# A change to a kernel

A Trainium2 kernel in raw Bass. Each change is traced through the code before it is run; then its result is given, and at the end why.

## The inputs

From the reference program:

~~~python
kernel_name = 'mk_hybrid_d2_jaxref_r8_174a96'
~~~

The reference program's inputs, by name, type and shape:

~~~text
L0_attn_a_x: float32 [2, 1024, 128]
L0_attn_a_Wq: float32 [1024, 128]
L0_attn_a_Wk: float32 [256, 128]
L0_attn_a_Wv: float32 [256, 128]
L0_attn_a_Wo: float32 [128, 1024]
L0_attn_a_qA: float32 [8, 128]
L0_attn_a_qB: float32 [1024, 8]
L0_attn_a_kA: float32 [8, 128]
L0_attn_a_kB: float32 [256, 8]
L0_attn_a_vA: float32 [8, 128]
L0_attn_a_vB: float32 [256, 8]
L0_attn_a_oA: float32 [8, 1024]
L0_attn_a_oB: float32 [128, 8]
L0_attn_b_Wq: float32 [128, 128]
L0_attn_b_bq: float32 [128]
L0_attn_b_Wk: float32 [128, 128]
L0_attn_b_bk: float32 [128]
L0_attn_b_Wv: float32 [128, 128]
L0_attn_b_bv: float32 [128]
L0_attn_b_Wo: float32 [128, 128]
L0_attn_b_bo: float32 [128]
L0_ffn_gate_query: float32 [16, 128]
L0_ffn_log_temp: float32 []
L0_ffn_w1: float32 [16, 128, 512]
L0_ffn_b1: float32 [16, 512]
L0_ffn_w2: float32 [16, 512, 128]
L0_ffn_b2: float32 [16, 128]
L1_attn_a_Wq: float32 [128, 128]
L1_attn_a_Wk: float32 [128, 128]
L1_attn_a_Wv: float32 [128, 128]
L1_attn_a_Wo: float32 [128, 128]
L1_attn_b_time_decay: float32 [128]
L1_attn_b_time_first: float32 [128]
L1_attn_b_time_mix_k: float32 [1, 1, 128]
L1_attn_b_time_mix_v: float32 [1, 1, 128]
L1_attn_b_time_mix_r: float32 [1, 1, 128]
L1_attn_b_W_key: float32 [128, 128]
L1_attn_b_W_value: float32 [128, 128]
L1_attn_b_W_receptance: float32 [128, 128]
L1_attn_b_W_output: float32 [128, 128]
L1_ffn_ln1_w: float32 [128]
L1_ffn_c_attn_w: float32 [128, 384]
L1_ffn_c_proj_w: float32 [128, 128]
L1_ffn_ln2_w: float32 [128]
L1_ffn_router_w: float32 [128, 8]
L1_ffn_w1: float32 [128, 2048]
L1_ffn_w2: float32 [2048, 128]
~~~

## The kernel

This version passes the check below. Parts that the changes do not touch are left out, as marked.

~~~python
from contextlib import ExitStack, contextmanager
import concourse.bass as bass
from concourse import mybir
import numpy as np
F32 = mybir.dt.float32
U32 = mybir.dt.uint32
BF16 = mybir.dt.bfloat16
F32R = mybir.dt.float32r
ALU = mybir.AluOpType
ACT = mybir.ActivationFunctionType
AX = mybir.AxisListType.X
P = 128
B, T = 2, 1024
NT = T // P
TT = B * NT
N = B * T
HALF = 512
MASKED = -1.0e30
NQ, NKV, HD, RANK = 16, 4, 64, 8
# ... lines 20 to 32 left out
    def sb(self, name, shape, dt=F32):
        self.names[name] = self.names.get(name, 0) + 1
        if self.names[name] > 1:
            name = f"{name}_{self.names[name]}"
        return self.ctx.enter_context(self.nc.sbuf_tensor(name, shape, dt))
# ... lines 38 to 43 left out
    S.nc.multi_engine_barrier(list(S.nc.engines), sems_to_clear=range(min(nums), max(nums) + 1))
# ... lines 45 to 56 left out
def load(S, pairs):
    with phase(S, 1) as (block, (landed,)):
        @block.sync
        def _(sp):
            for dst, src in pairs:
                sp.dma_start(dst, src).then_inc(landed, 16)
            sp.wait_ge(landed, 16 * len(pairs))
def layer_norm(S, src, wcol=None):
    with phase(S, 6) as (block, (dve_done, var_ready, std_ready, xn_ready, tp_ready, tp_read)):
        @block.vector
        def _(dve):
# ... lines 68 to 77 left out
            for t in range(TT):
                dve.tensor_scalar(S.XN[:, t, :], src[:, t, :], S.mv[:, t, 0:1], S.rstd[:, t:t + 1],
                                  ALU.subtract, ALU.mult).then_inc(xn_ready, 1)
# ... lines 81 to 90 left out
        def _(act):
            act.wait_ge(var_ready, 1)
            act.activation(S.rstd[:], S.rstd[:], ACT.Sqrt).then_inc(std_ready, 1)
            for g in range(TT // 4):
                act.wait_ge(tp_ready, g + 1)
                act.activation(S.XTf[:, g * HALF:(g + 1) * HALF], S.PS[:, g % 2, :], ACT.Copy,
                               scale=1.0 if wcol is None else wcol).then_inc(tp_read, 1)
class Unit:
    def __init__(self, chains, dst, bias=None, add_scale=None, rows=P, func=None, scale=None,
                 row_bias=None):
        self.chains, self.dst, self.bias, self.add_scale, self.rows = chains, dst, bias, add_scale, rows
        self.func, self.scale, self.row_bias = func, scale, row_bias
def products(S, units):
    on_dve = [u.add_scale is not None or u.row_bias is not None or (n % 2 == 0 and u.func is None) for n, u in enumerate(units)]
    before = [sum(on_dve[:n + 1]) for n in range(len(units))]
    def used(u):
        return max(sl.stop for sl, _ in u.chains)
    with phase(S, 3) as (block, (bank_ready, dve_read, act_read)):
        @block.tensor
        def _(pe):
            for n, u in enumerate(units):
# ... lines 112 to 116 left out
                for sl, chain in u.chains:
                    for i, (lhsT, rhs) in enumerate(chain):
# ... lines 119 to 121 left out
        def _(dve):
            for n, u in enumerate(units):
# ... lines 124 to 127 left out
                if u.add_scale is not None:
                    dve.scalar_tensor_tensor(u.dst, bank, u.add_scale, u.dst, ALU.mult, ALU.add).then_inc(dve_read, 1)
                elif u.row_bias is not None:
                    dve.tensor_tensor(u.dst.rearrange("p (t c) -> p t c", c=P), bank.rearrange("p (t c) -> p t c", c=P),
                                      u.row_bias.unsqueeze(1).to_broadcast([P, HALF // P, P]), ALU.add).then_inc(dve_read, 1)
                elif u.scale is not None:
                    dve.tensor_scalar(u.dst, bank, u.scale, None, ALU.mult).then_inc(dve_read, 1)
                elif u.bias is not None:
                    dve.tensor_scalar(u.dst, bank, u.bias, None, ALU.add).then_inc(dve_read, 1)
                else:
                    dve.tensor_copy(u.dst, bank).then_inc(dve_read, 1)
        @block.scalar
        def _(act):
            for n, u in enumerate(units):
# ... lines 142 to 145 left out
                act.activation(u.dst, bank, u.func or (ACT.Identity if u.bias is not None else ACT.Copy),
                               bias=u.bias if u.bias is not None else 0.0,
                               scale=u.scale if u.scale is not None else 1.0).then_inc(act_read, 1)
def channel_units(S, w, dst, src=None, bias=None, func=None, scale=None):
    src = S.XTf if src is None else src
    return [Unit([(slice(0, HALF), [(w, src[:, n * HALF:(n + 1) * HALF])])], dst[:, n * HALF:(n + 1) * HALF],
                 bias=bias, func=func, scale=scale) for n in range(N // HALF)]
def token_units(S, w, dst, src=None, add_scale=None, bias=None):
    src = S.XTf if src is None else src
    units = []
    for g in range(TT // 4):
        chains = [(slice(k * P, (k + 1) * P), [(src[:, (4 * g + k) * P:(4 * g + k + 1) * P], w)]) for k in range(4)]
        units.append(Unit(chains, dst[:, 4 * g:4 * g + 4, :].rearrange("p t c -> p (t c)"), add_scale=add_scale,
                          row_bias=bias))
    return units
def units_of(nk):
    out = []
    for side in range(2):
        js = range(4 * side, 4 * side + 4)
        for kt in range(nk(js[-1])):
            out.append((side, kt, P * next(n for n, j in enumerate(js) if nk(j) > kt)))
    return out
def row_groups(nk):
    if nk(NT - 1) == 1:
        return [(0, 1, 2, 3), (4, 5, 6, 7)]
    return [(j,) for pair in zip(range(NT - 1, 3, -1), range(4)) for j in pair]
def schedule(nh, nk, lead, group, row_sums, after):
    units, groups = units_of(nk), row_groups(nk)
    L = max(len(units), 5)
    behind = (2 * L + 4 if len(groups) < NT else L + L // 2 + 1) if lead else 0
    at = [[] for _ in range(nh * L + behind + 12)]
    if lead:
        for h in range(nh):
# ... lines 179 to 183 left out
            at[spot + (2 if row_sums else 0)].append(("parts", h, 0))
            at[h * L + (L if len(groups) < NT else L + 2)].append(("turn", h, 0))
    for h in range(nh):
        g0 = h * L + behind
        for u, (side, kt, c0) in enumerate(units):
# ... lines 189 to 197 left out
def attention(S, F, nh, nk, tri, use_max):
# ... lines 199 to 201 left out
    BUFS, BUFP = 4, S.Pt.shape[1]
    with phase(S, 26) as (block, sems):
# ... lines 204 to 212 left out
        def wait_part(eng, U, every, usual, signals):
            who = maker(U, every, usual)
            eng.wait_ge(signals[who], sum(maker(V, every, usual) == who for V in range(U + 1)))
# ... lines 216 to 219 left out
        def lo_part(eng, U, c0, done):
# ... lines 221 to 225 left out
            eng.tensor_tensor(S.Pl[:, b, c0:HALF], S.Pt[:, b, c0:HALF], S.Ph[:, b, c0:HALF].bitcast(F32),
                              ALU.subtract).then_inc(done, 1)
        banks = (4, 5) if lead else (0, 1, 2, 3, 4, 5)
        turns = [e for events in at for e in events if e[0] in ("rows", "turn", "spread")]
        turn_of = {e: m for m, e in enumerate(turns)}
# ... lines 231 to 236 left out
        def _(sp):
            def load_c(h):
                sp.wait_ge(c_copied, h + 1)
                if h >= BUFS:
                    sp.wait_ge(cols_ready, (h - BUFS + 1) * nu)
                    if F.row_sums:
                        sp.wait_ge(spread_done, 2 * (h - BUFS + 1))
                for i, rows in enumerate(F.c_rows(h)):
                    sp.dma_start(rows, S.ct[24 * i:24 * (i + 1), h % 2, :]).then_inc(c_loaded[h % BUFS], 16)
            def load_head(h):
                if not F.n_load:
                    return
                if h >= BUFS:
                    sp.wait_ge(cols_ready, (h - BUFS + 1) * nu)
                F.load(sp, h, loaded[h % BUFS])
# ... lines 252 to 277 left out
        def _(pe):
# ... lines 279 to 292 left out
            for events in at:
                for what, h, i in events:
                    if what == "rows":
# ... lines 296 to 298 left out
                        for n, j in enumerate(groups[i]):
# ... lines 300 to 309 left out
                    elif what == "turn":
                        rows_free((what, h, i))
                        pe.wait_ge(c_split, h + 1)
                        pe.transpose(c_psum(h), S.cs[:, h % 2, 0:F.parts_rows // NT, :].rearrange("p a j -> p (a j)"),
# ... lines 314 to 338 left out
                    elif what == "values_hi":
# ... lines 340 to 346 left out
                        if whole(U):
                            pe.wait_ge(exp_done, U + 1)
                            pe.matmul(out, F.v_tile(h, kt).bitcast(F32), S.Pt[:, U % BUFP, c0:HALF], start=start,
                                      stop=(h + 1) % F.group == 0 and kt == nk(4 * side + 3) - 1,
                                      skip_group_check=True).then_inc(pv_done, 1)
                        else:
                            hi_made(pe, U)
                            pe.matmul(out, F.v_tile(h, kt), S.Ph[:, U % BUFP, c0:HALF], start=start, stop=False,
                                      skip_group_check=True)
                    elif what == "values_lo" and not whole(h * nu + i):
# ... lines 357 to 359 left out
                        pe.matmul(PS[0:F.m, 6 + side, c0:HALF], F.v_tile(h, kt), S.Pl[:, U % BUFP, c0:HALF],
# ... lines 361 to 363 left out
        def _(dve):
            own = Chain(dve, split_done)
            def three_parts(x, out, last):
                own.link(dve.tensor_copy(out[:, 0, :], x))
                own.link(dve.tensor_tensor(x, x, out[:, 0, :], ALU.subtract))
                own.link(dve.tensor_copy(out[:, 1, :], x))
                own.link(dve.tensor_tensor(x, x, out[:, 1, :], ALU.subtract))
# ... lines 371 to 373 left out
            for events in at:
                for what, h, i in events:
# ... lines 376 to 382 left out
                    elif what == "parts":
# ... lines 384 to 395 left out
                    elif what == "split":
                        U, c0 = h * nu + i, units[i][2]
                        if maker(U, F.hi_every, "act") == "dve":
# ... lines 399 to 401 left out
                            dve.tensor_copy(S.Ph[:, U % BUFP, c0:HALF], S.Pt[:, U % BUFP, c0:HALF]).then_inc(hi_dve, 1)
                        if maker(U, F.lo_every, "pool") == "dve":
                            lo_part(dve, U, c0, lo_dve)
                    elif what == "divide":
                        dve.wait_ge(pv_done, h * nu + last_unit(units, i) + 1)
                        if F.row_sums:
                            dve.wait_ge(spread_done, 2 * h + i + 1)
                            F.divide(dve, h, i, div_step, divided, rows_bank(("spread", h, i), HALF))
                        else:
                            F.divide(dve, h, i, div_step, divided)
        @block.scalar
        def _(act):
            for events in at:
                for what, h, i in events:
                    if what == "cols":
                        side, kt, c0 = units[i]
                        U = h * nu + i
                        act.wait_ge(cols_ready, U + 1)
                        if U >= BUFP:
                            act.wait_ge(pv_done, U - BUFP + 1)
                        b, bank = U % BUFP, PS[:, banks[U % len(banks)], c0:HALF]
                        if maker(U, F.hi_every, "act") == "act":
                            act.activation(S.Ph[:, b, c0:HALF], bank, ACT.Exp).then_inc(hi_act, 1)
                        act.activation(S.Pt[:, b, c0:HALF], bank, ACT.Exp).then_inc(exp_done, 1)
                    elif what == "row_sum":
                        j = groups[i][0]
                        act.wait_ge(max_done, h * nr + i + 1)
                        if i == 0 and h >= 2:
                            act.wait_ge(c_turned, h - 1)
                        if h or i:
                            act.wait_ge(row_summed, h * nr + i)
                        act.activation(S.idle[:], rows_bank(("rows", h, i), T), ACT.Exp, bias=S.nmax[:, h % 2, j:j + 1],
                                       accum_out=S.rsum[:, h % 2, j:j + 1]).then_inc(row_summed, 1)
def last_unit(units, side):
    return max(u for u, x in enumerate(units) if x[0] == side)
class NarrowHeads:
    group, n_load, n_values, v_bufs, v_steps, m = 4, 4, B * NH, 4, 1, 96
    row_sums, parts_rows, n_c = False, 3 * NT, 1
    def __init__(self, S, parts, OT, use_max):
        self.after = (3, 4, 1) if use_max else (4, 6, 1)
        self.whole_every, self.hi_every, self.lo_every = (0, 0, 3) if use_max else (0, 2, 2)
        self.S, self.parts, self.OT = S, parts, OT
    def load(self, sp, h, sem):
        (qp, kp), (b, h0) = self.parts, divmod(h, NH)
        for i in range(3):
            sp.dma_start(self.S.Qst[24 * i:24 * (i + 1), h % 4, :],
                         qp[h0, i, :, b, :].unsqueeze(0).to_broadcast([3, HD8, T])).then_inc(sem, 16)
        sp.dma_start(self.S.Kst[0:72, h % 4, :],
                     kp[h0, :, :, b, :].rearrange("j r t -> (j r) t").unsqueeze(0).to_broadcast([3, 24, T])).then_inc(sem, 16)
    def rows_mm(self, pe, h, j, out, c0, c1, stop):
        S = self.S
        return pe.matmul(out, S.Qst[0:96, h % 4, j * P:(j + 1) * P], S.Kst[0:96, h % 4, c0:c1], start=True, stop=stop,
                         skip_group_check=True)
    def cols_mm(self, pe, h, kt, out, q0, q1, stop):
        S = self.S
        return pe.matmul(out, S.Kst[:, h % 4, kt * P:(kt + 1) * P], S.Qst[:, h % 4, q0:q1], start=True, stop=stop,
                         skip_group_check=True)
    def c_rows(self, h):
        return [self.S.Qst[96:99, h % 4, :]]
    def prepare_v(self, pool, h, step):
        S, c, (b, h0) = self.S, HD8 * (h % 4), divmod(h, NH)
        to = S.Vm[:, h % 4, :, 0:64].rearrange("p t (i c) -> p t i c", i=2)[:, :, :, c:c + HD8]
        pool.tensor_copy(to, S.Vs[:, b, :, :, HD8 * h0:HD8 * (h0 + 1)]).then_inc(step, 1)
    def v_tile(self, h, kt):
        return self.S.Vm[:, h % 4, kt, :]
    def divide(self, dve, h, side, step, divided):
        S, (b, g) = self.S, divmod(h // 4, NH // 4)
        n, cols, ch = 2 * (h // 4) + side, slice(side * HALF, (side + 1) * HALF), slice(32 * g, 32 * (g + 1))
        bank, last = S.PS[:, 6 + side, :], g == NH // 4 - 1
        done = 2 * n + 4 * b + 2 * (last and side)
        if done:
            dve.wait_ge(step, done)
        dve.tensor_copy(S.Ou[ch, side, :], bank[32:64, :]).then_inc(step, 1)
        dve.tensor_copy(S.Rs[ch, side, :], bank[64:96, :]).then_inc(step, 1)
        dve.wait_ge(step, done + 1)
        dve.tensor_tensor(S.Ou[ch, side, :], bank[0:32, :], S.Ou[ch, side, :], ALU.add).then_inc(divided, 1)
        if last:
            dve.wait_ge(step, done + 2)
            dve.reciprocal(S.Rs[:, side, :], S.Rs[:, side, :]).then_inc(step, 1)
            dve.wait_ge(step, done + 3)
# ... lines 482 to 536 stand in the diff
        attention(S, NarrowHeads(S, (S.q_parts, S.k_parts), split_b(OT), use_max), B * NH, nk, tri, use_max)
        S.ctx = outer
def split_b(t):
    return t.rearrange("p (b t) -> p b t", b=B)
class WideHeads:
    group, n_load, n_values, v_bufs, v_steps, m = 1, 0, 1, 1, 2, P
    row_sums, parts_rows, n_c = True, 6 * NT, 2
    whole_every, hi_every, lo_every = 0, 4, 3
    after = 3, 4, 1
    def __init__(self, S, Kh, Kl, V, OT):
        self.S, self.Kh, self.Kl, self.V, self.OT = S, Kh, Kl, V, OT
    def rows_mm(self, pe, h, j, out, c0, c1, stop):
        q = self.S.Qw[:, h, j * P:(j + 1) * P]
        b = h // REP
        pe.matmul(out, q, self.Kh[:, b, c0:c1], start=True, stop=False, skip_group_check=True)
        return pe.matmul(out, q, self.Kl[:, b, c0:c1], start=False, stop=stop, skip_group_check=True)
    def cols_mm(self, pe, h, kt, out, q0, q1, stop):
        q, b = self.S.Qw[:, h, q0:q1], h // REP
        pe.matmul(out, self.Kh[:, b, kt * P:(kt + 1) * P], q, start=True, stop=False, skip_group_check=True)
        pe.matmul(out, self.Kl[:, b, kt * P:(kt + 1) * P], q, start=False, stop=False, skip_group_check=True)
        return pe.matmul(out, self.S.ones_b[:], self.S.crow[:, h % 4, q0:q1], start=False, stop=stop, skip_group_check=True)
    def c_rows(self, h):
        return [self.S.crow[0:3, h % 4, :], self.S.irow[0:3, h % 4, :]]
    def prepare_v(self, pool, h, step):
        hi, lo, v = self.S.Vm[:, :, :, 0:HD], self.S.Vm[:, :, :, HD:P], self.V[:, :, :, 0:HD]
        pool.tensor_copy(hi, v).then_inc(step, 1)
        pool.wait_ge(step, 1)
        pool.tensor_tensor(lo, v, hi.bitcast(F32), ALU.subtract).then_inc(step, 1)
    def v_tile(self, h, kt):
        return self.S.Vm[:, h // REP, kt, :]
    def spread(self, pe, h, side, out):
        return pe.matmul(out, self.S.ones_b[:], self.S.irow[:, h % 4, side * HALF:(side + 1) * HALF], start=True, stop=True)
    def divide(self, dve, h, side, step, divided, inv):
        S, n, ch = self.S, 2 * h + side, slice(HD * (h % 2), HD * (h % 2 + 1))
        bank, o = S.PS[:, 6 + side, :], S.Ou[ch, side, :]
        dve.tensor_copy(o, bank[HD:P, :]).then_inc(step, 1)
        dve.wait_ge(step, 2 * n + 1)
        dve.tensor_tensor(o, bank[0:HD, :], o, ALU.add).then_inc(step, 1)
        dve.wait_ge(step, 2 * n + 2)
        dve.tensor_tensor(self.OT[ch, h // REP, h % REP // 2, side * HALF:(side + 1) * HALF], o, inv[ch, :], ALU.mult).then_inc(divided, 1)
def attention_l0a(S, D):
    with ExitStack() as ctx:
        outer, S.ctx = S.ctx, ctx
        V = S.sb("l0a_v", [P, B, NT, P])
        Kh, Kl = S.sb("l0a_kh", [P, B, T], F32R), S.sb("l0a_kl", [P, B, T], F32R)
        S.Qw = S.sb("l0a_qw", [P, B * REP, T], F32R)
        S.crow, S.irow = S.sb("l0a_crow", [P, 4, T], BF16), S.sb("l0a_irow", [P, 4, T], BF16)
        S.Vm, S.Ou = S.sb("l0a_vm", [P, B, NT, P], F32R), S.sb("l0a_ou", [P, 2, HALF])
        S.idle = S.sb("l0a_idle", [P, T], BF16)
        W = S.sb("l0a_w", [P, 896])
        lb, la = S.sb("l0a_lb", [RANK, 896]), S.sb("l0a_la", [RANK, 3, P])
        wo, oa, ob = S.sb("l0a_wo", [P, 2, P]), S.sb("l0a_oa", [RANK, 2 * P]), S.sb("l0a_ob", [RANK, P])
        OT = S.sb("l0a_ot", [P, B, 2, T])
        cosT, sinT = S.sb("l0a_cos", [P, T]), S.sb("l0a_sin", [P, T])
        load(S, [(la[:], D["l0a_la"]), (ob[:], D["l0a_ob"]), (cosT[:], D["rope_cos"]), (sinT[:], D["rope_sin"])])
        with phase(S, 1) as (block, (set_up,)):
            @block.gpsimd
            def _(pool):
                pool.memset(S.crow[:], 0.0)
                pool.memset(S.irow[:], 0.0)
        with S.nc.Fori(0, NKV) as g:
            load(S, [(W[:], D["l0a_w"][g]), (lb[:], D["l0a_lb"][g]), (wo[:], D["l0a_wo"][g]), (oa[:], D["l0a_oa"][g])])
            lora = [(slice(0, HALF), [(la[:, 0, :], lb[:, 0:512])], W[:, 0:512]),
                    (slice(0, 256), [(la[:, 1, :], lb[:, 512:768])], W[:, 512:768]),
                    (slice(0, 128), [(la[:, 2, :], lb[:, 768:896])], W[:, 768:896]),
                    (slice(0, 128), [(oa[:, 0:P], ob[:])], wo[:, 0, :]),
                    (slice(0, 128), [(oa[:, P:2 * P], ob[:])], wo[:, 1, :])]
            products(S, [Unit([(sl, ch)], dst, add_scale=LORA_SCALE) for sl, ch, dst in lora])
            with ExitStack() as S.ctx:
                t_cos, t_sin = S.sb("l0a_tc", [P, 2, HALF]), S.sb("l0a_ts", [P, 2, HALF])
                t_sum, t_hi = S.sb("l0a_sum", [P, 2, HALF]), S.sb("l0a_hi", [P, 2, HALF], F32R)
                jobs = []
                for b in range(B):
                    heads = [(slice(HD * (h % 2), HD * (h % 2 + 1)), S.Qw[0:HD, REP * b + h, :], S.Qw[HD:P, REP * b + h, :])
                             for h in range(REP)]
                    jobs += [(b, W[:, 0:128], W[:, 128:256], HD ** -0.5, heads[0:2]),
                             (b, W[:, 256:384], W[:, 384:512], HD ** -0.5, heads[2:4]),
                             (b, W[:, 512:640], W[:, 640:768], 1.0, [(slice(0, P), Kh[:, b, :], Kl[:, b, :])])]
                rope_project(S, split_b(S.XTf), jobs, cosT, sinT, t_cos, t_sin, t_sum, t_hi)
            Vf, units = V.rearrange("p b t c -> p (b t) c"), []
# ... lines 617 to 621 left out
            with ExitStack() as S.ctx:
                S.Pt, S.Ph, S.Pl = (S.sb("l0a_" + n, [P, 6, HALF], dt) for n, dt in (("p", F32), ("ph", F32R), ("pl", F32R)))
                attention(S, WideHeads(S, Kh, Kl, V, OT), B * REP, lambda j: NT, None, True)
            units = []
            for t4 in range(TT // 4):
                b, tok = divmod(4 * t4, NT)
# ... lines 628 to 632 left out
        S.ctx = outer
def rope_project(S, x, jobs, cosT, sinT, t_cos, t_sin, t_sum, t_hi):
    units = [(job, n) for job in jobs for n in range(T // HALF)]
    with phase(S, 6) as (block, (bank_ready, bank_read, summed, hi_done, lo_done, copied)):
        @block.tensor
        def _(pe):
            for u, ((b, w, ws, scale, targets), n) in enumerate(units):
# ... lines 640 to 645 left out
        def _(dve):
            def low(u):
                (b, w, ws, scale, targets), n = units[u]
                dve.wait_ge(hi_done, u + 1)
                for i, (ch, hi, lo) in enumerate(targets):
                    ins = dve.scalar_tensor_tensor(lo[:, n * HALF:(n + 1) * HALF], t_sum[ch, u % 2, :], scale,
                                                   t_hi[ch, u % 2, :].bitcast(F32), ALU.mult, ALU.subtract)
                ins.then_inc(lo_done, 1)
            for u, ((b, w, ws, scale, targets), n) in enumerate(units):
# ... lines 655 to 666 left out
        def _(pool):
            for u, ((b, w, ws, scale, targets), n) in enumerate(units):
# ... lines 669 to 674 left out
        def _(act):
            for u, ((b, w, ws, scale, targets), n) in enumerate(units):
                act.wait_ge(summed, u + 1)
                act.activation(t_hi[:, u % 2, :], t_sum[:, u % 2, :], ACT.Copy, scale=scale).then_inc(hi_done, 1)
                for ch, hi, lo in targets:
                    ins = act.activation(hi[:, n * HALF:(n + 1) * HALF], t_sum[ch, u % 2, :], ACT.Copy, scale=scale)
                ins.then_inc(copied, 1)
def moe_l0(S, D):
    with ExitStack() as ctx:
        outer, S.ctx = S.ctx, ctx
        tA, dA = S.sb("snk_t", [P, NT, B * E0]), S.sb("snk_d", [P, NT, B * E0])
        R = B * E0
        mA, sA, lA, xA, pA = (S.sb(f"snk_{x}", [P, NT * B]) for x in "mslxp")
        rtemp = S.sb("snk_rt", [P, 1])
        nmB, sB, lB, vB, nvB = (S.sb(f"snk_b{x}", [R, 1]) for x in ("nm", "s", "l", "v", "nv"))
        top, idx, idxf = S.sb("top_v", [R, CAP]), S.sb("top_i", [R, CAP], U32), S.sb("top_f", [R, CAP])
# ... lines 691 to 694 left out
        OH = S.sb("onehot", [P, B, NT, E0 * CAP])
        place = OH.rearrange("p b j s -> p (b j s)")[0:R, :]
        eB, aB = place[:, 0:T], place[:, T:2 * T]
        dg = place[:, 2 * T:2 * T + 2 * R * CAP].rearrange("p (i r c) -> p i r c", i=2, r=R)
        OHT = S.sb("onehot_t", [P, NS, T])
# ... lines 700 to 704 left out
        XT = split_b(S.XTf)
        PS = S.PS
        with phase(S, 9) as (block, (lg, dve_done, to_act, from_act, tp, bc, spread, columns, landed)):
            psl = PS[:, 0, 0:NT * R].rearrange("p (j r) -> p j r", r=R)
# ... lines 709 to 711 left out
            def _(sp):
                for q in range(4):
                    es = slice(4 * q, 4 * q + 4)
                    sp.dma_start(W1[:, es, :], D["l0f_w1"][q].rearrange("e p f -> p e f")).then_inc(landed, 16)
                    sp.dma_start(W2[:, es, :, :].rearrange("p e f c -> p (e f) c"),
                                 D["l0f_w2"][q].rearrange("e (f p) c -> p (e f) c", p=P)).then_inc(landed, 16)
                    sp.dma_start(b1[:, es, :], D["l0f_b1"][q]).then_inc(landed, 16)
                    for i in range(4):
                        sp.dma_start(b2[CAP * i:CAP * (i + 1), q, :],
                                     D["l0f_b2"][q, i:i + 1, :].to_broadcast([CAP, P])).then_inc(landed, 16)
                sp.wait_ge(landed, 16 * 7 * 4)
            @block.tensor
            def _(pe):
                for j in range(NT):
# ... lines 726 to 729 left out
                for it in range(SINK):
                    pe.wait_ge(bc, 2 * it + 1)
                    for j in range(NT):
                        m = pe.transpose(psB[:, j * P:(j + 1) * P], tA[:, j, :], S.ident[:])
                    m.then_inc(tp, 1)
                    if it < SINK - 1:
                        pe.wait_ge(bc, 2 * it + 2)
                        pe.matmul(psv, vB[:].to_broadcast([R, P]), S.ident[0:R, 0:R], start=True,
# ... lines 738 to 765 left out
            def _(dve):
# ... lines 767 to 775 left out
                def wide(x):
                    return x[:].unsqueeze(2).to_broadcast([P, NT * B, E0])
                for it in range(SINK):
                    ch.link(dve.tensor_reduce(mA[:], t3, AX, ALU.max))
                    dve.tensor_tensor(d3, t3, wide(mA), ALU.subtract).then_inc(to_act, 1)
# ... lines 781 to 785 left out
                    ch.link(dve.tensor_scalar(xA[:], sA[:], 1.0, None, ALU.subtract))
# ... lines 787 to 794 left out
                    dve.tensor_tensor(t3, t3, wide(mA), ALU.subtract).then_inc(bc, 1)
# ... lines 796 to 799 left out
                    if it < SINK - 1:
                        dve.tensor_tensor(vB[:], lB[:], nmB[:], ALU.subtract).then_inc(bc, 1)
                        dve.wait_ge(tp, 2 * it + 2)
                        ch.link(dve.tensor_tensor(tA[:], tA[:], psv.unsqueeze(1).to_broadcast([P, NT, R]),
                                                  ALU.subtract))
                    else:
                        ch.link(dve.tensor_tensor(nvB[:], nmB[:], lB[:], ALU.subtract))
# ... lines 807 to 819 left out
                for i, v in enumerate((idxf, top)):
                    dve.tensor_tensor(dg[:, i, :, :], v[:].unsqueeze(1).to_broadcast([R, R, CAP]),
                                      S.ident[0:R, 0:R].unsqueeze(2).to_broadcast([R, R, CAP]),
                                      ALU.mult).then_inc(spread, 1)
                for i, out in enumerate((IB, GB)):
                    dve.wait_ge(tp, 2 * SINK - 1 + i + 1)
                    ch.link(dve.tensor_copy(out[:], PS[:, 4 + 2 * i:6 + 2 * i, :].rearrange("p a c -> p (a c)")))
                for i, (row, col) in enumerate(((IB, idxc), (GB, gc))):
# ... lines 828 to 835 left out
                for b in range(B):
                    for j in range(NT):
                        dve.tensor_scalar(OH[:, b, j, :], IB[:, b * E0 * CAP:(b + 1) * E0 * CAP],
                                          S.tokid[:, j:j + 1], None, ALU.is_equal)
        products(S, [Unit([(slice(0, HALF), [(S.XN[:, b * NT + j, :], OH[:, b, j, :]) for j in range(NT)])],
# ... lines 841 to 891 left out
        for b in range(B):
            for t4 in range(NT // 4):
# ... lines 894 to 896 left out
                t0 = b * NT + 4 * t4
                units.append(Unit(chains, S.X[:, t0:t0 + 4, :].rearrange("p t c -> p (t c)"), add_scale=1.0))
        products(S, units)
        S.ctx = outer
def attention_l0b(S, D):
    with ExitStack() as ctx:
        outer, S.ctx = S.ctx, ctx
        Q, K, V, OT = (S.sb(f"l0b_{x}", [P, N]) for x in "qkvo")
        w, bias = S.w["L0_attn_b"], S.b_rows
        with ExitStack() as S.ctx:
            QKt, sq = S.sb("l0b_qk_t", [P, 2, TT, P]), S.sb("l0b_sq", [P, 4, NT, P])
            norm, half_bo = S.sb("l0b_norm", [P, 4, NT, NH]), S.sb("l0b_half_bo", [P, P])
            products(S, token_units(S, w["q"], QKt[:, 0], bias=bias[:, 0, :]) + token_units(S, w["k"], QKt[:, 1], bias=bias[:, 1, :])
                     + token_units(S, w["v"], V.rearrange("p (t c) -> p t c", c=P), bias=bias[:, 2, :]))
            chunks = [(QKt[:, i, NT * b:NT * (b + 1), :], (Q, K)[i][:, b * T:(b + 1) * T]) for i in range(2) for b in range(B)]
            with phase(S, 9) as (block, (squared, summed, rooted, inverse, done, divided, turned, copied, halved)):
                @block.scalar
                def _(act):
                    for c, (x, out) in enumerate(chunks):
# ... lines 916 to 919 left out
                    for c, (x, out) in enumerate(chunks):
                        act.wait_ge(turned, c + 1)
                        banks = S.PS[:, 2 * (c % 2):2 * (c % 2) + 2, :].rearrange("p a c -> p (a c)")
                        act.activation(out, banks, ACT.Copy).then_inc(copied, 1)
                @block.vector
                def _(dve):
# ... lines 926 to 931 left out
                    for c, (x, out) in enumerate(chunks):
# ... lines 933 to 938 left out
                        dve.scalar_tensor_tensor(heads, heads, L0B_SCALE if c < B else 1.0,
                                                 norm[:, c].unsqueeze(3).to_broadcast([P, NT, NH, HD8]), ALU.mult,
                                                 ALU.mult).then_inc(divided, 1)
                @block.tensor
                def _(pe):
                    for c, (x, out) in enumerate(chunks):
# ... lines 945 to 947 left out
                        for t in range(NT):
# ... lines 949 to 951 left out
                def _(pool):
                    pool.tensor_scalar(half_bo[:], bias[:, 3, :], 0.5, None, ALU.mult).then_inc(halved, 1)
                    pool.wait_ge(halved, 1)
                    pool.tensor_tensor(S.X[:], S.X[:], half_bo[:].unsqueeze(1).to_broadcast([P, TT, P]), ALU.add)
        S.ctx = ctx
        narrow_attention(S, Q, K, V, OT, lambda j: j + 1, "diag", False)
        products(S, token_units(S, w["o"], S.X, src=OT, add_scale=0.5))
        S.ctx = outer
def attention_l1a(S, D):
    with ExitStack() as ctx:
        outer, S.ctx = S.ctx, ctx
        Q, K, V, OT = (S.sb(f"l1a_{x}", [P, N]) for x in "qkvo")
        w = S.w["L1_attn_a"]
        products(S, channel_units(S, w["q"], Q, scale=HD8 ** -0.5) + channel_units(S, w["k"], K)
                 + token_units(S, w["v"], V.rearrange("p (t c) -> p t c", c=P)))
        narrow_attention(S, Q, K, V, OT, lambda j: 1, "window", True)
        products(S, token_units(S, w["o"], S.X, src=OT, add_scale=1.0))
        S.ctx = outer
def block_l1(S, D):
    with ExitStack() as ctx:
        outer, S.ctx = S.ctx, ctx
# ... lines 973 to 977 left out
        layer_norm(S, Y, wcol=S.ln1[:])
        with ExitStack() as inner:
            S.ctx = inner
            Q, K, V, OT = (S.sb(f"l1f_{x}", [P, N]) for x in "qkvo")
            wa = S.w["c_attn"]
            products(S, channel_units(S, wa[:, 0:P], Q, scale=HD8 ** -0.5) + channel_units(S, wa[:, P:2 * P], K)
                     + token_units(S, wa[:, 2 * P:3 * P], V.rearrange("p (t c) -> p t c", c=P)))
            narrow_attention(S, Q, K, V, OT, lambda j: j + 1, "diag", True)
            products(S, token_units(S, S.w["c_proj"], Y, src=OT, add_scale=1.0))
        S.ctx = ctx
        layer_norm(S, Y, wcol=S.ln2[:])
# ... lines 989 to 993 left out
        S.ctx = outer
def moe_l1(S, D, Y):
    lo, ex = S.sb("rt_l", [P, TT, E1]), S.sb("rt_e", [P, TT, E1])
# ... lines 997 to 1002 left out
    def load_pair(sp, i, pair, landed):
        sp.dma_start(W1[:, i, :], D["l1f_w1"][pair]).then_inc(landed, 16)
        sp.dma_start(W2[:, i, :, :], D["l1f_w2"][pair].rearrange("(f p) c -> p f c", p=P)).then_inc(landed, 16)
    with phase(S, 5) as (block, (routed, shifted, exped, done, first)):
        @block.sync
        def _(sp):
            load_pair(sp, 0, 0, first)
            sp.wait_ge(first, 32)
# ... lines 1011 to 1017 left out
        def _(act):
            act.wait_ge(shifted, 1)
            act.activation(ex[:], lo[:], ACT.Exp).then_inc(exped, 1)
        @block.vector
        def _(dve):
            ch = Chain(dve, done)
            def wide(x):
                return x.to_broadcast([P, TT, E1])
            dve.wait_ge(routed, 1)
            ch.link(dve.tensor_reduce(mx[:], psr, AX, ALU.max))
            dve.tensor_tensor(lo[:], psr, wide(mx[:].unsqueeze(2)), ALU.subtract).then_inc(shifted, 1)
# ... lines 1029 to 1041 left out
            ch.link(dve.tensor_tensor(t8[:, :, 0:2], t8[:, :, 0:2], sm[:].unsqueeze(2).to_broadcast([P, TT, 2]), ALU.mult))
            iota8 = S.iota[:, 0:E1].unsqueeze(1).to_broadcast([P, TT, E1])
            for i, g in enumerate((gate, g2)):
# ... lines 1045 to 1047 left out
    with S.nc.Fori(0, E1 // 4) as body:
        with phase(S, 6) as (block, (landed, following, h_ready, gelu_done, y_ready, y_read)):
            @block.sync
            def _(sp):
                load_pair(sp, 1, body * 2 + 1, landed)
                sp.wait_ge(y_ready, 8)
                load_pair(sp, 0, body * 2 + 2, following)
                sp.wait_ge(landed, 32)
                sp.wait_ge(following, 32)
# ... lines 1057 to 1098 left out
def rwkv(S, D):
    with ExitStack() as ctx:
        outer, S.ctx = S.ctx, ctx
        T1 = T + 1
        Xs = S.sb("rw_x", [P, B, T1])
        mix = S.sb("rw_mix", [P, N])
        K, V, R = (S.sb(f"rw_{x}", [P, N]) for x in "kvr")
# ... lines 1106 to 1108 left out
        mixb = split_b(mix)
        with phase(S, 2) as (block, (done, to_act)):
            @block.vector
            def _(dve):
# ... lines 1113 to 1116 left out
                dve.tensor_copy(Xs[:, :, 1:T1], split_b(S.XTf))
# ... lines 1118 to 1123 left out
        for i, (name, dst) in enumerate((("k", K), ("v", V), ("r", R))):
            with phase(S, 1) as (block, (done,)):
                @block.vector
                def _(dve):
                    ch = Chain(dve, done)
                    ch.link(dve.tensor_scalar(mixb, Xs[:, :, 1:T1], S.tmix[:, i:i + 1], None, ALU.mult))
                    dve.scalar_tensor_tensor(mixb, Xs[:, :, 0:T], om[:, i:i + 1], mixb, ALU.mult, ALU.add)
            products(S, channel_units(S, S.w["rwkv"][name], dst, src=mix, func=ACT.Sigmoid if name == "r" else None))
        u = S.tfirst[:]
        with phase(S, 3) as (block, (dve_done, exp_in, exp_out)):
            @block.vector
            def _(dve):
                ch = Chain(dve, dve_done)
                nexp = 0
                for b in range(B):
                    k, v, r = (split_b(x)[:, b, :] for x in (K, V, R))
                    a, bc, a2, b2 = (split_b(x)[:, b, :] for x in (A, Bc, A2, B2))
                    no = mixb[:, b, :]
                    prev, cur = slice(0, T), slice(1, T1)
                    ch.link(dve.tensor_tensor_scan(O[:, b, cur], wdec[:].to_broadcast([P, T]), k, -1e38, ALU.add, ALU.max))
                    ch.link(dve.scalar_tensor_tensor(no, k, u, O[:, b, prev], ALU.add, ALU.max))
                    dve.tensor_tensor(a, O[:, b, prev], no, ALU.subtract).then_inc(exp_in, 1)
                    dve.scalar_tensor_tensor(bc, k, u, no, ALU.add, ALU.subtract).then_inc(exp_in, 1)
                    dve.scalar_tensor_tensor(a2, O[:, b, prev], wdec[:], O[:, b, cur], ALU.add, ALU.subtract).then_inc(exp_in, 1)
                    dve.tensor_tensor(b2, k, O[:, b, cur], ALU.subtract).then_inc(exp_in, 1)
                for b in range(B):
                    k, v, r = (split_b(x)[:, b, :] for x in (K, V, R))
                    a, bc, a2, b2 = (split_b(x)[:, b, :] for x in (A, Bc, A2, B2))
                    no = mixb[:, b, :]
                    prev, cur = slice(0, T), slice(1, T1)
# ... lines 1154 to 1166 left out
            def _(act):
                for b in range(B):
                    for i, x in enumerate((A, Bc, A2, B2)):
                        act.wait_ge(exp_in, 4 * b + i + 1)
                        xb = split_b(x)[:, b, :]
                        act.activation(xb, xb, ACT.Exp).then_inc(exp_out, 1)
        products(S, token_units(S, S.w["rwkv"]["o"], S.X, src=K, add_scale=1.0))
        S.ctx = outer
SQUARES = ["l0b_q", "l0b_k", "l0b_v", "l0b_o", "l1a_q", "l1a_k", "l1a_v", "l1a_o", "c_proj",
           "rw_k", "rw_v", "rw_r", "rw_o"]
PACKED = [(n, P) for n in SQUARES + ["ident", "hidden", "hidden_t", "group", "ones"]] + [
    ("c_attn", 3 * P), ("router", E1), ("gq", E0), ("ln1", 1), ("ln2", 1), ("tmix", 3),
    ("tdecay", 1), ("tfirst", 1), ("iota", T), ("tokid", NT)]
def program(nc, D, out, layers=range(8)):
    with ExitStack() as ctx:
        S = Stage(nc, ctx)
        S.X, S.XN = S.sb("x_res", [P, TT, P]), S.sb("x_norm", [P, TT, P])
        S.XTf = S.sb("x_norm_t", [P, N])
        S.stats, S.mv, S.rstd = S.sb("ln_stats", [P, TT, 6]), S.sb("ln_mv", [P, TT, 2]), S.sb("ln_rstd", [P, TT])
        S.PS = ctx.enter_context(nc.psum_tensor("psum_banks", [P, 8, HALF], F32))
# ... lines 1187 to 1189 left out
        S.ident, S.group, S.ones, S.iota, S.tokid = (at[x] for x in ("ident", "group", "ones", "iota", "tokid"))
        S.ln1, S.ln2, S.tmix, S.tdecay, S.tfirst = (at[x] for x in ("ln1", "ln2", "tmix", "tdecay", "tfirst"))
        S.gq = at["gq"]
        S.rowmask = S.sb("rowmask", [P, 4, 96])
        S.ident_b, S.ones_b, S.tri_q = (S.sb(x, [P, P], BF16) for x in ("ident_b", "ones_b", "tri_q"))
        S.tri_k = S.sb("tri_k", [P, HALF], BF16)
        S.w = {"L0_attn_b": {x: at[f"l0b_{x}"] for x in "qkvo"}, "L1_attn_a": {x: at[f"l1a_{x}"] for x in "qkvo"},
               "c_attn": at["c_attn"], "c_proj": at["c_proj"], "router": at["router"],
               "rwkv": {x: at[f"rw_{x}"] for x in "kvro"}}
        S.b_rows = S.sb("b_rows", [P, 4, P])
        S.ltemp = S.sb("ltemp", [P, 1])
        S.nmax, S.cs, S.ct = S.sb("neg_max", [P, 2, NT]), S.sb("c_split", [P, 2, 6, NT], BF16), S.sb("c_turned", [6 * NT, 2, P], BF16)
        S.rsum = S.sb("row_sums", [P, 2, NT])
        S.q_parts, S.k_parts = (nc.dram_tensor(n, (NH, 3, HD8, B, T), BF16).ap() for n in ("q_parts", "k_parts"))
        load(S, [(S.X[:], D["x"].rearrange("(t p) c -> p t c", p=P)), (packed[:], D["packed"]),
                 (S.rowmask[:], D["rowmask"].to_broadcast([P, 4, 96])),
                 (S.b_rows[:], D["b_rows"].to_broadcast([P, 4, P])),
                 (S.ltemp[:], D["ltemp"].to_broadcast([P, 1]))])
        with phase(S, 1) as (block, (narrowed,)):
            @block.vector
            def _(dve):
# ... lines 1211 to 1213 left out
                dve.tensor_copy(S.tri_k.rearrange("p (r q) -> p r q", q=P), at["hidden_t"].unsqueeze(1).to_broadcast([P, 4, P]))
# ... lines 1215 to 1218 left out
        with phase(S, 1) as (block, (stored,)):
            @block.sync
            def _(sp):
                sp.dma_start(out.rearrange("(t p) c -> p t c", p=P), S.X[:]).then_inc(stored, 16)
                sp.wait_ge(stored, 16)
def layouts(i):
# ... lines 1225 to 1230 left out
    for g in range(NKV):
        q, k, v = [], [], []
        for pair in range(2):
            h0 = g * REP + 2 * pair
            for order in (half, swap):
                q += [h0 * HD + order, (h0 + 1) * HD + order]
        for order in (half, swap):
            k += [g * HD + order] * 2
# ... lines 1239 to 1269 left out
    D["iota"] = np.tile(np.arange(T, dtype=f), (P, 1))
    D["tokid"] = (np.arange(P)[:, None] + P * np.arange(NT)[None, :]).astype(f)
    D["rowmask"] = np.concatenate([np.zeros((4, 64), f), np.kron(np.eye(4, dtype=f), np.ones((1, HD8), f))], 1)[None]
    inv = (f(1) / np.power(f(10000.0), np.arange(0, HD, 2, dtype=f) / f(HD))).astype(f)
    ang = np.arange(T, dtype=f)[:, None] * inv[None, :]
# ... lines 1275 to 1278 left out
def kernel(**inputs):
# ... lines 1280 to 1288 left out
    return r.results[0]["out_x"].reshape(B, T, P)
~~~

## The check

Each version is built for the chip and then run in the instruction-level simulator with its race detector on. The run must end, and the outputs must be finite and agree with the reference within bounds. A version can fail by a data race, a semaphore race, a deadlock, NaN or inf, wrong values, a read of memory that it has not written, or a refusal by the build. The simulator fills memory that was never written with NaN and refuses most reads of bytes that still belong to an earlier tile. The race detector takes semaphore waits and drains, with what follows from them, as order. Queue order serves between TensorE's matmuls and transposes, except in the row-tile case below; on another engine it does not order a compute instruction's write after an earlier compute instruction's read, whatever the distance. It also counts as data races, when nothing orders them, two engines on one PSUM bank and 32-partition quadrant, reads included; two matmuls from different row tiles of one tiling mode into one bank and quadrant; and two Pool instructions in which different Q7 cores both read or both write the same 16 partitions, the cores being counted from each operand's start partition. A wait on an engine's compute instruction covers its earlier compute instructions. Most reads of SBUF or PSUM bytes last written under another tensor's name are refused, padding included.

## Change 1, to the kernel above

~~~diff
--- before.py
+++ after.py
@@ -482,55 +482,55 @@
             dve.wait_ge(divided, n + 1)
             dve.tensor_tensor(self.OT[:, b, cols], S.Ou[:, side, :], S.Rs[:, side, :], ALU.mult).then_inc(step, 1)
 def split_heads(S, jobs, V):
-    chunks = [(x, dst, b) for x, dst in jobs for b in range(B)]
+    chunks = [(split_b(x)[:, b, :], dst, b) for x, dst in jobs for b in range(B)]
+    order = [(n, i) for pair in (range(0, 2), range(2, 4)) for i in range(3) for n in pair]
+    made = {ni: k + 1 for k, ni in enumerate(order)}
+    left = {ni: k + 1 for k, ni in enumerate(ni for ni in order if ni[1] < 2)}
     with phase(S, 5) as (block, (part_done, rest_done, stored, zeroed, v_hi)):
         @block.gpsimd
         def _(pool):
+            pool.memset(S.Kst[64:128, :, :], 0.0).then_inc(zeroed, 1)
+            pool.wait_ge(zeroed, 1)
+            pool.memset(S.Kst[96:99, :, :], 1.0).then_inc(zeroed, 1)
+            pool.wait_ge(zeroed, 2)
+            for h in (0, 1):
+                pool.tensor_copy(S.Vm[:, h, :, :], S.rowmask[:, h:h + 1, :].to_broadcast([P, NT, 96]))
             for b in range(B):
-                hi, lo = S.Vs[:, b, :, 0, :], S.Vs[:, b, :, 1, :]
-                pool.tensor_copy(hi, V[:, b]).then_inc(v_hi, 1)
                 pool.wait_ge(v_hi, b + 1)
-                pool.tensor_tensor(lo, V[:, b], hi.bitcast(F32), ALU.subtract)
-            for h in range(4):
-                pool.tensor_copy(S.Vm[:, h, :, :], S.rowmask[:, h:h + 1, :].to_broadcast([P, NT, 96]))
+                pool.tensor_tensor(S.Vs[:, b, :, 1, :], V[:, b], S.Vs[:, b, :, 0, :].bitcast(F32), ALU.subtract)
         @block.scalar
         def _(act):
-            for n, (x, dst, b) in enumerate(chunks):
-                xb = split_b(x)[:, b, :]
-                if n >= 2:
-                    act.wait_ge(stored, 48 * (n - 1))
-                for i in range(3):
-                    if i:
-                        act.wait_ge(rest_done, 2 * n + i)
-                    act.activation(S.parts[:, n % 2, i, :], xb, ACT.Copy).then_inc(part_done, 1)
+            for n, i in order:
+                if i:
+                    act.wait_ge(rest_done, left[n, i - 1])
+                act.activation(S.parts[:, n, i, :], chunks[n][0], ACT.Copy).then_inc(part_done, 1)
+                if (n, i) in ((1, 0), (1, 1)):
+                    act.activation(S.Vs[:, i, :, 0, :], V[:, i], ACT.Copy).then_inc(v_hi, 1)
+            for h in (2, 3):
+                act.activation(S.Vm[:, h, :, :], S.rowmask[:, h:h + 1, :].to_broadcast([P, NT, 96]), ACT.Copy)
         @block.vector
         def _(dve):
-            for n, (x, dst, b) in enumerate(chunks):
-                xb = split_b(x)[:, b, :]
-                for i in range(2):
-                    dve.wait_ge(part_done, 3 * n + i + 1)
-                    dve.tensor_tensor(xb, xb, S.parts[:, n % 2, i, :], ALU.subtract).then_inc(rest_done, 1)
-                if n < 2:
-                    dve.memset((S.Qst, S.Kst)[n][64:128, :, :], 0.0).then_inc(zeroed, 1)
-            dve.wait_ge(zeroed, 2)
-            dve.memset(S.Kst[96:99, :, :], 1.0)
+            dve.memset(S.Qst[64:128, :, :], 0.0)
+            for n, i in order:
+                if i < 2:
+                    dve.wait_ge(part_done, made[n, i])
+                    xb = chunks[n][0]
+                    dve.tensor_tensor(xb, xb, S.parts[:, n, i, :], ALU.subtract).then_inc(rest_done, 1)
         @block.sync
         def _(sp):
-            for n, (x, dst, b) in enumerate(chunks):
-                sp.wait_ge(part_done, 3 * n + 3)
-                if n >= 1:
-                    sp.wait_ge(stored, 48 * n)
-                for i in range(3):
-                    sp.dma_start(dst[:, i, :, b, :], S.parts[:, n % 2, i, :]).then_inc(stored, 16)
-            sp.wait_ge(stored, 48 * len(chunks))
+            for n, i in order:
+                sp.wait_ge(part_done, made[n, i])
+                dst, b = chunks[n][1:]
+                sp.dma_start(dst[:, i, :, b, :], S.parts[:, n, i, :]).then_inc(stored, 16)
+            sp.wait_ge(stored, 16 * len(order))
 def narrow_attention(S, Q, K, V, OT, nk, tri, use_max):
     with ExitStack() as ctx:
         outer, S.ctx = S.ctx, ctx
         S.Qst, S.Kst = S.sb("q_stack", [P, 4, T], BF16), S.sb("k_stack", [P, 4, T], BF16)
-        S.parts = S.sb("parts", [P, 2, 3, T], BF16)
+        S.parts = S.sb("parts", [P, 4, 3, T], BF16)
         S.Vm = S.sb("v_masked", [P, 4, NT, 96], F32R)
         S.Rs, S.Ou = S.sb("sum_inv", [P, 2, HALF]), S.sb("o_sum", [P, 2, HALF])
-        S.Pt, S.Ph, S.Pl = (S.sb(n, [P, 8, HALF], dt) for n, dt in (("probs", F32), ("probs_hi", F32R), ("probs_lo", F32R)))
+        S.Pt, S.Ph, S.Pl = (S.sb(n, [P, 7, HALF], dt) for n, dt in (("probs", F32), ("probs_hi", F32R), ("probs_lo", F32R)))
         S.Vs = S.sb("v_split", [P, B, NT, 2, P], F32R)
         V = V.rearrange("p (b t c) -> p b t c", b=B, c=P)
         split_heads(S, [(Q, S.q_parts), (K, S.k_parts)], V)
~~~

### Trace

1. Hunk by hunk.
 - `chunks` now holds the already sliced `xb`; new `order`, `made` and `left`.
 - Pool takes the `Kst[64:128]` zeros, the `Kst[96:99]` ones, Vm heads 0 and 1, and the low half of `Vs`.
 - Act writes parts in `order`, the high half of `Vs`, and Vm heads 2 and 3.
 - DVE zeroes `Qst[64:128]` without a count and subtracts in `order`.
 - SP stores one piece per wait, with one final wait on `stored`.
 - `parts` goes from 2 to 4 slots. `Pt`, `Ph`, `Pl` go from 8 to 7 slots.

2. Numbers. `order` is (0,0) (1,0) (0,1) (1,1) (0,2) (1,2), then the same for 2 and 3. `made` therefore runs 1..12: made[0,0]=1, made[1,0]=2, made[0,1]=3, made[1,1]=4, made[2,0]=7, made[3,2]=12. `left` counts only i < 2: (0,0)=1, (1,0)=2, (0,1)=3, (1,1)=4, (2,0)=5, (3,0)=6, (2,1)=7, (3,1)=8. DVE skips i = 2 in its loop and so increments `rest_done` in exactly that order. Act increments `part_done` only on the part copies, so the extra `v_hi` copies do not shift `made`.

3. First trips. Act writes parts[0,0], part_done=1. DVE waits for 1 and rewrites chunk 0. Act (0,1) waits `left[0,0]` = 1, reads the remainder, and part_done=3. DVE (0,1) waits for 3. Could DVE read its own previous write of `xb` too early? The Trainium skill's VectorE page says the drain alone does not make a same-engine read after write safe. Here the chain is DVE rest_done 1, Act wait, Act part_done 3, DVE wait, which orders it. The same wait puts Act's read before DVE's overwrite.

4. Middle and last trips. Act (2,0) has no wait and needs none: K is untouched so far and slot 2 of `parts` is fresh. Act (2,1) waits 5, and (3,2) waits `left[3,1]` = 8, reached by the last DVE subtraction. No DVE instruction waits for an Act piece that needs a later DVE one, so there is no cycle.

5. Removed waits. `act.wait_ge(stored, 48 * (n - 1))` protected reuse of slot n % 2. With `[P, 4, 3, T]` and index n in 0..3, each piece is written once per call, so nothing is reused. SP's `sp.wait_ge(stored, 48 * n)` also goes. Twelve DMAs may then be in flight on one count. Only `16 * len(order)` = 192 is waited for, and that value needs every engine's increment of all twelve; no intermediate value is used. Destinations `dst[:, i, :, b, :]` are disjoint.

6. `v_hi`. Act copies V[:, 0] after (1,0) and V[:, 1] after (1,1), since the index i there is 0 then 1. Pool waits b + 1, which are the matching counts, then reads the high half and V and writes the low half. High and low are separate 128-column blocks. An Act Copy into F32R is already used for `t_hi`, so the operand is legal, and the rounding error is taken up by the subtraction.

7. Pool neighbours. `memset(S.Kst[64:128])` starts at 64, so by its start partition core 2 writes 96-111. The next memset starts at 96 and core 0 writes there. That is a different core on the same 16 partitions. `pool.wait_ge(zeroed, 1)` lies between them. The Vm copies start at 0, where core 6 owns 96-111; `pool.wait_ge(zeroed, 2)` covers that pair. All later Pool operands start at 0, so the cores agree. The GPSIMD page asks for precisely such a wait on the producer's completion.

8. Is anything left unwritten? Kst rows 64-127 get zeros and 96-98 get ones; loads fill 0-71. Qst rows 64-127 get zeros from DVE, loads fill 0-71, and c rows fill 96-98. Vm heads 0, 1 (Pool) and 2, 3 (Act) are all covered, each reading its own row of `rowmask` as a broadcast. The uncounted writes at the end (Act Vm, Pool low half) rest on the end of the phase, whose lines are left out. The passing version likewise ended Pool and DVE with uncounted writes that other engines then read, and the printed line `multi_engine_barrier(list(S.nc.engines)...)` takes all engines.

9. Space, per partition. Permanent: X, XN, XTf 24576; stats, mv, rstd 576; packed 3751 floats = 15004; rowmask 1536; three bf16 squares 768; tri_k 1024; b_rows 2048; small ones 836. That gives 46368. Q, K, V, OT are 32768. Narrow: Qst and Kst 16384, parts 24576, Vm 12288, Rs and Ou 8192, probabilities 7*2048*3 = 43008, Vs 16384, in all 120832. The sum is 199968. In `block_l1` a Y, allocated in left-out lines, would by its use as a `[P, TT, P]` operand add 8192, giving 208160 against 208 KiB = 212992. That leaves 4832 bytes. The change is +12288 - 6144 = +6144; eight slots would have reached 214304, so the seventh-slot cut fits the budget. What else the left-out lines hold stays open.

10. Seven probability slots. `BUFP = S.Pt.shape[1]` is 7 and the printed indices use `U % BUFP`. Exp U waits `pv_done` ≥ U - 6, which means the value product of unit U - 7 is done. Example: U = 7 waits for 1, U = 20 waits for 14. Can PE be stuck before that product? If `after = (4, 6, 1)` holds the high, low and split lags, low of U - 7 sits at step U - 1, ahead of high of U at U + 4. The schedule lines themselves are left out. Wide heads run with only six slots, though with lags (3, 4, 1). The margin looks adequate.

11. With an odd slot count and `hi_every` 2, one `Ph` slot alternates between Act and DVE makers. Act writes after the `pv_done` wait. DVE's high copy reads `Pt` of exp U, which itself followed that wait; its own wait lines are left out. The product of U - 7 had consumed both halves. Narrow heads with `use_max` already had a maker period of 3 against 8 slots, and wide heads 4 against 6.

12. Weighing. No fault was found on the printed lines. The riskiest new access is Pool's overlapping memset of `Kst[96:99]`, closed by `pool.wait_ge(zeroed, 1)`, with `zeroed` 2 for what follows. What remains uncertain is the last few KiB of SBUF in `block_l1`. The version is expected to pass.

Verdict before the run: it passes the check (chance of passing: 87 in 100).

### Result

The version passed the check.

## Why change 1 passed

A near version was refused by the build:

~~~text
AssertionError: ran out of SBUF while allocating tensor v_split_3 (dt.float32r[128, 2, 8, 2, 128]); need 16384B, have 14880B (base=214464, top=229344)
  line 1217, in program: stages[n](S, D)
  line 984, in block_l1: narrow_attention(S, Q, K, V, OT, lambda j: j + 1, "diag", True)
  line 533, in narrow_attention: S.Vs = S.sb("v_split", [P, B, NT, 2, P], F32R)
  line 37, in sb: return self.ctx.enter_context(self.nc.sbuf_tensor(name, shape, dt))
~~~

From that version to this one:

~~~diff
--- before.py
+++ after.py
@@ -492,5 +492,6 @@
             pool.memset(S.Kst[64:128, :, :], 0.0).then_inc(zeroed, 1)
             pool.wait_ge(zeroed, 1)
-            pool.memset(S.Kst[96:99, :, :], 1.0)
+            pool.memset(S.Kst[96:99, :, :], 1.0).then_inc(zeroed, 1)
+            pool.wait_ge(zeroed, 2)
             for h in (0, 1):
                 pool.tensor_copy(S.Vm[:, h, :, :], S.rowmask[:, h:h + 1, :].to_broadcast([P, NT, 96]))
@@ -530,5 +531,5 @@
         S.Vm = S.sb("v_masked", [P, 4, NT, 96], F32R)
         S.Rs, S.Ou = S.sb("sum_inv", [P, 2, HALF]), S.sb("o_sum", [P, 2, HALF])
-        S.Pt, S.Ph, S.Pl = (S.sb(n, [P, 8, HALF], dt) for n, dt in (("probs", F32), ("probs_hi", F32R), ("probs_lo", F32R)))
+        S.Pt, S.Ph, S.Pl = (S.sb(n, [P, 7, HALF], dt) for n, dt in (("probs", F32), ("probs_hi", F32R), ("probs_lo", F32R)))
         S.Vs = S.sb("v_split", [P, B, NT, 2, P], F32R)
         V = V.rearrange("p (b t c) -> p b t c", b=B, c=P)
~~~

The tightest place is SBUF space in `block_l1`, where `narrow_attention` runs beside the most other tensors. Growing `parts` from 2 to 4 slots adds 12288 bytes per partition.

The near version kept `[P, 8, HALF]` for `Pt`, `Ph` and `Pl`. Its message puts the base at 214464 and the top at 229344, so 14880 bytes were left for `v_split_3`, which needs 16384: 1504 short. The line with `[P, 7, HALF]` frees 3 * 512 * 4 = 6144 bytes. The base becomes 208320, `v_split_3` ends at 224704, and 4640 bytes stay free. The deciding rule is the allocator's limit, stated by the message.

The smaller ring stays coherent because `BUFP = S.Pt.shape[1]` feeds both the `U % BUFP` indices and `act.wait_ge(pv_done, U - BUFP + 1)`.

The near version also lacked the second `zeroed` increment and `pool.wait_ge(zeroed, 2)`. Without them, the `Kst[96:99]` memset (core 0, counted from start 96) and the `Vm` copies (core 6 on partitions 96-111, counted from start 0) are unordered writes to the same 16 partitions, which the stated check calls a data race. The build stopped first, so this was not run.

In the split, four `parts` slots for four chunks remove all reuse, and `made` and `left` match the issue order.

On a chip. No chip run of this version is shown, and a pass in the simulator leaves that open.

The trace in hindsight. Step 9 decided it: the space sum, with the seven-slot cut seen as what makes the growth fit.

Its figures are slightly off. "4832" should be 4640 free, by the message's base and top. If allocation starts at 16384, "208160" should be 208320, "214304" should be 214464, and the budget "212992" should be 212960, since the top is 229344. The printed tensors do sum to 199968; the missing 160 bytes are likely padding and left-out tensors.

Steps 2 to 7 recount correctly, including the two `zeroed` waits. Step 7 overstates its source with "precisely": the GPSIMD page asks for the wait where a Pool instruction reads what a different core wrote, while these pairs are write against write, which the stated check covers. Step 8 rested on the left-out end of the phase, step 9 on a `Y` allocated out of view, step 10 on a guess at how `after` sets the schedule, and step 11 on unseen wait lines. The pass settles the space doubt and, for the simulator, the seven-slot schedule.

To carry over. When a change deepens one buffer and thins another to pay for it, add up the bytes per partition at the call with the most live tensors, and check that the thinned ring's indices and reuse wait both take their depth from the new shape.
